# A change to a kernel

A Trainium2 kernel in raw Bass. Each change is traced through the code before it is run; then its result is given, and at the end why.

## The inputs

From the reference program:

~~~python
kernel_name = 'mk_xattn_ffn_d2_seqx_r8_6f5bc6'
~~~

The reference program's inputs, by name, type and shape:

~~~text
x: float32 [4, 256, 256]
ctx_2048: float32 [4, 512, 256]
mask_BxS2_ik0: int32 [4, 512]
L0_xattn_Wq: float32 [256, 256]
L0_xattn_bq: float32 [256]
L0_xattn_Wk: float32 [256, 256]
L0_xattn_bk: float32 [256]
L0_xattn_Wv: float32 [256, 256]
L0_xattn_bv: float32 [256]
L0_xattn_Wo: float32 [256, 256]
L0_xattn_bo: float32 [256]
L0_xattn_ln_gamma: float32 [256]
L0_xattn_ln_beta: float32 [256]
L0_xattn_residual_scale: float32 []
L0_ffn_w_router: float32 [8, 256]
L0_ffn_wg: float32 [8, 640, 256]
L0_ffn_wu: float32 [8, 640, 256]
L0_ffn_wd: float32 [8, 256, 640]
L0_ffn_sg: float32 [2, 640, 256]
L0_ffn_su: float32 [2, 640, 256]
L0_ffn_sd: float32 [2, 256, 640]
L1_xattn_Wq: float32 [256, 256]
L1_xattn_bq: float32 [256]
L1_xattn_Wkv: float32 [256, 512]
L1_xattn_bkv: float32 [512]
L1_xattn_Wp: float32 [256, 256]
L1_xattn_bp: float32 [256]
L1_ffn_Wr: float32 [256, 8]
L1_ffn_Wg: float32 [8, 256, 176]
L1_ffn_Wu: float32 [8, 256, 176]
L1_ffn_Wd: float32 [8, 176, 256]
L1_ffn_Sg: float32 [256, 704]
L1_ffn_Su: float32 [256, 704]
L1_ffn_Sd: float32 [704, 256]
L1_ffn_Wsg: float32 [256, 1]
~~~

## The kernel

This version passes the check below. Parts that the changes do not touch are left out, as marked.

~~~python
import math
from contextlib import ExitStack
import concourse.bass as bass
from concourse import mybir
F32 = mybir.dt.float32
F32R = mybir.dt.float32r
BF16 = mybir.dt.bfloat16
F16 = mybir.dt.float16
I32 = mybir.dt.int32
ALU = mybir.AluOpType
ACT = mybir.ActivationFunctionType
AX = mybir.AxisListType
P = 128
BATCH, SEQ, KEYS, D = 4, 256, 512, 256
H, HD = 16, 16
NT = BATCH * SEQ // P
NK = BATCH * KEYS // P
KT = KEYS // P
QT = SEQ // P
C = D // P
ROW = 32
EPS = 1e-5
SHIFT = 1280.0
MAGIC = 1.5 * 2.0 ** 23
# ... lines 25 to 35 left out
        self.ring, self.ahead, self.before, self.after = ring, ahead, before, after
        self.reach, self.last = ring // steps, NE + before + after - 1
# ... lines 38 to 47 left out
ROWS = {n: i * D for i, n in enumerate(("bv0", "bo0", "gamma", "beta", "bq1", "bk1", "bv1", "bp1"))}
def warm_up(pe, bank, lhs, rhs, matmuls=10):
    for _ in range(matmuls):
        pe.matmul(bank, lhs, rhs, start=True, stop=True)
# ... lines 52 to 55 left out
        self.eng, self.sh = eng, sh
    def __call__(self, ins):
        self.each((ins,))
    def each(self, instructions):
        for ins in instructions:
            self.sh.dve_steps += 1
            ins.then_inc(self.sh.dve_step, 1)
        self.eng.wait_ge(self.sh.dve_step, self.sh.dve_steps)
def transpose_split_pe(pe, sh, turn, source, banks, halves=(0, 1)):
    for half in halves:
# ... lines 66 to 71 left out
def transpose_split_act(act, sh, turn, banks, halves=(0, 1)):
    for half in halves:
# ... lines 74 to 78 left out
def transpose_split_dve(dve, sh, turn, banks, halves=(0, 1)):
    for half in halves:
# ... lines 81 to 85 left out
def three_pass(pe, out, lhs, rhs, start, stop, check=True):
    last = None
    for c in range(C):
        (l_hi, l_lo), (r_hi, r_lo) = lhs(c), rhs(c)
        for n, (a, b) in enumerate(((l_hi, r_hi), (l_hi, r_lo), (l_lo, r_hi))):
            last = pe.matmul(out, a, b, start=start and c == 0 and n == 0, stop=stop and c == C - 1 and n == 2,
                             skip_group_check=not check)
    return last
def weight(sh, name, c, lo=0, hi=None):
    at, cols = WEIGHTS[name]
    layer, at = (1, at - CUT) if at >= CUT else (0, at)
    a = at + c * cols + lo
    b = at + c * cols + (cols if hi is None else hi)
    return sh.w_hi[layer][:, a:b], sh.w_lo[layer][:, a:b]
# ... lines 100 to 116 left out
        def sb(name, shape, dt=F32):
            return ctx.enter_context(nc.sbuf_tensor(f"{name}_{tag}", shape, dt))
        self.sh, self.layer, self.experts = sh, layer, experts
        self.heads_turn, self.turn = (1, 2) if layer == 0 else (4, 5)
# ... lines 121 to 129 left out
        sh = self.sh
# ... lines 131 to 172 left out
        sh, at = self.sh, ROWS["beta" if self.layer == 0 else "bp1"]
# ... lines 174 to 176 left out
        own, at = slice(2 * pair, 2 * pair + 2), ROWS["gamma"]
# ... lines 178 to 182 left out
        tiles, own = range(half * NT // 2, (half + 1) * NT // 2), self.own(half)
# ... lines 184 to 187 left out
        own = self.own(half)
# ... lines 189 to 196 left out
        sh, delta = self.sh, self.delta
# ... lines 198 to 209 left out
        for half in range(2):
# ... lines 211 to 223 left out
        def sb(name, shape, dt=F32):
            return ctx.enter_context(nc.sbuf_tensor(f"{name}_{tag}", shape, dt))
        self.sh, self.router, self.experts = sh, router, experts
        self.turn, self.layer = (2, 0) if router == "r0" else (5, 1)
# ... lines 228 to 242 left out
        sh, cols = self.sh, slice(half * 512, (half + 1) * 512)
# ... lines 244 to 249 left out
        sh, wide = self.sh, self.wide
        logits_moved, logits_turned = sh.router[1:3]
        for half in range(2):
# ... lines 253 to 258 left out
        sh, rank, chosen = self.sh, self.rank, self.chosen
# ... lines 260 to 287 left out
        sh, router, layer, experts = self.sh, self.router, self.layer, self.experts
# ... lines 289 to 322 left out
        sh, experts, picks, parts, sums = self.sh, self.experts, self.picks, self.parts, self.sums
# ... lines 324 to 357 left out
def attention0_block(nc, sh, dram, sem):
    W = QT * P
# ... lines 360 to 362 left out
    flat_parts = {"flat_q": nc.dram_tensor("flat_q_halves", (2, 2, P, W), F32, kind="Internal").ap(),
                  "flat_k": nc.dram_tensor("flat_k_halves", (2, 2, P, KEYS), F32, kind="Internal").ap()}
    with ExitStack() as ctx:
        def sb(name, shape, dt=F32):
            return ctx.enter_context(nc.sbuf_tensor(name, shape, dt))
# ... lines 368 to 374 left out
        ctx_raw = sb("ctx_raw", [P, C, KEYS])
        ctx_hi, ctx_lo = sb("ctx_hi", [P, C, KEYS], F32R), sb("ctx_lo", [P, C, KEYS], F32R)
        flat_q = [sb(f"flat_q{i}", [P, W], F32R) for i in range(2)]
        flat_k = [sb(f"flat_k{i}", [P, KEYS], F32R) for i in range(2)]
        queries = [sb(f"queries{i}", [P, H // 2, W], F32R) for i in range(2)]
# ... lines 380 to 385 stand in the diff
        score = [ctx.enter_context(nc.psum_tensor(f"score0_{i}", [P, 4, W], F32)) for i in range(2)]
        out = [ctx.enter_context(nc.psum_tensor(f"out0_{i}", [P, 512], F32)) for i in range(2)]
        xt_banks = [score[n // 2][:, n % 2 * 2:n % 2 * 2 + 2, :].rearrange("p a n -> p (a n)") for n in range(4)]
        ctx_in, ctx_hi_done, ctx_split, clip_turn = sem("ctx_in"), sem("ctx_hi_done"), sem("ctx_split"), sem("clip_turn")
# ... lines 390 to 395 left out
        with nc.Block() as block:
            @block.sync
            def _(sp):
                sp.dma_start(sh.x[:, :, :], dram["x"]).then_inc(x_in, 16)
                sp.dma_start(weights_raw[:, 0:CUT], dram["weights"][:, 0:CUT]).then_inc(w0_in, 16)
                sp.dma_start(ctx_raw[:, :, :], dram["ctx"][0]).then_inc(ctx_in, 16)
                sp.dma_start(sh.rows[:, :], dram["rows"].to_broadcast([P, len(ROWS) * D])).then_inc(rows_in, 16)
                sp.dma_start(weights_raw[:, CUT:], dram["weights"][:, CUT:]).then_inc(w1_in, 16)
                def to_slots(n, half, turn):
# ... lines 405 to 413 left out
                    for slot in range(SLOTS):
                        for i in range(2):
                            rows = slice(slot * ROW + i * HD, slot * ROW + (i + 1) * HD)
                            sp.dma_start(queries[half][rows, i::2, :].bitcast(F32), flat_parts["flat_q"][half, slot // 2].rearrange(
                                "(k i d) n -> i d k n", i=2, d=HD)[i]).then_inc(slots_in[half], 16)
                    sp.wait_ge(flat_out[1], 32 * n + 32)
                    for slot in range(SLOTS):
                        rows = slice(slot * ROW, (slot + 1) * ROW)
                        sp.dma_start(keys[half][rows, :, :].bitcast(F32), flat_parts["flat_k"][half, slot % 2].rearrange(
                            "(k r) n -> r k n", r=ROW)).then_inc(slots_in[half], 16)
                def load_ctx(batch):
                    sp.wait_ge(ctx_split, batch)
                    sp.dma_start(ctx_raw[:, :, :], dram["ctx"][batch % BATCH]).then_inc(ctx_in, 16)
                sp.wait_ge(zeroed, 2)
# ... lines 428 to 433 stand in the diff
                    to_slots(2 * b + 3, 1, b + 1)
                to_slots(2 * BATCH - 2, 0, BATCH - 1)
# ... lines 436 to 438 left out
                sp.wait_ge(ctx_in, 16 * BATCH)
            @block.gpsimd
            def _(pool):
                pool.memset(sh.ident[:, :], 0.0).then_inc(pool_set, 1)
# ... lines 443 to 445 left out
                for i in range(2):
                    pool.memset(queries[i][:, :, :].bitcast(F32), 0.0).then_inc(zeroed, 1)
# ... lines 448 to 630 left out
            def _(dve):
# ... lines 632 to 637 left out
                def take_values(pair, count):
                    dve.wait_ge(v_done, count)
                    bias = sh.rows[:, ROWS["bv0"]:ROWS["bv0"] + D].rearrange("p (h d) -> p h d", h=H)
# ... lines 641 to 644 left out
                def finish(group, batch, quad):
                    dve.wait_ge(turn_done, group + 3)
                    turned = proj[1][:, 0:QT * P].rearrange("p (t h d) -> p t h d", t=QT, h=4)
# ... lines 648 to 677 left out
                for i in range(2):
                    dve.memset(values[:, 2 * i:2 * i + 2, :, HD:HD + 1], 1.0).then_inc(init, 1)
                dve.wait_ge(init, 5)
                dve.sem_inc(exp_done, 2)
                dve.sem_inc(pv_done, 2)
                dve.sem_inc(turn_free, 1)
# ... lines 684 to 688 left out
                dve.tensor_scalar(sh.exp_max[:, :, 0], mask_f[:, :], EXP_CLIP, EXP_FLOOR, ALU.mult,
                                  ALU.add).then_inc(mask_set, 1)
                dve.memset(sh.exp_min[:, :], EXP_FLOOR).then_inc(mask_set, 1)
                dve.wait_ge(rows_in, 16)
                take_values(0, 1)
# ... lines 694 to 699 stand in the diff
                        if more and g % 2:
                            low(2 * b + g // 2 + 2, g // 2)
                        if more and g == 3:
                            take_values(0, 2 * b + 3)
                        if g == 0:
                            take_values(1, 2 * b + 2)
                            if more:
                                dve.wait_ge(ctx_in, 16 * b + 32)
                                split(b + 1)
                        batch = b if g else (b + BATCH - 1) % BATCH
# ... lines 710 to 716 left out
class Experts:
    def __init__(self, nc, ctx, sem, ffn):
        w, S, tag = ffn.width, ffn.ring, ffn.name
        def sb(n, shape, dt=F32):
            return ctx.enter_context(nc.sbuf_tensor(f"{n}_{tag}", shape, dt))
# ... lines 722 to 724 left out
        self.hi = [sb(f"weights_hi{k}", [P, self.gu_cols + D], F32R) for k in range(S)]
        self.lo = [sb(f"weights_lo{k}", [P, self.gu_cols + D], F32R) for k in range(S)]
# ... lines 727 to 748 left out
def experts_block(nc, sh, dram, sem, own, tag_n, router, out=None, ctx_early=None):
    ffn = own.ffn
    w, K, S, L, tag = ffn.width, ffn.steps, ffn.ring, ffn.ahead, ffn.name
    HALF = NT * P // 2
    TH = NT // 2
# ... lines 754 to 762 left out
    with ExitStack() as ctx:
        def sb(n, shape, dt=F32):
            return ctx.enter_context(nc.sbuf_tensor(f"{n}_{tag}", shape, dt))
        raw, hi, lo = own.raw, own.hi, own.lo
# ... lines 767 to 776 left out
        gate = [ctx.enter_context(nc.psum_tensor(f"gate{i}_{tag}", [P, 512], F32)) for i in range(2)]
        up = [ctx.enter_context(nc.psum_tensor(f"up{i}_{tag}", [P, 512], F32)) for i in range(2)]
# ... lines 779 to 781 left out
        first = routing.layer == 0
        blank = rows_out[0][:, :, :].rearrange("p s d -> p (s d)")
        blank_set, rows_blank = (sem("blank_set"), sem("rows_blank")) if first else (None, None)
        pair, turn_bank, row_y = (gate[0], up[0], gate[1]), up[1], (y[2], y[3], y[0])
# ... lines 786 to 800 left out
        def nth(step, it=0):
# ... lines 802 to 1144 left out
                    mix(3)
                    dve.wait_ge(mixed, 8 * TQ)
def keys_queries1_block(nc, sh, dram, sem):
# ... lines 1148 to 1155 stand in the diff
            return ctx.enter_context(nc.sbuf_tensor(f"{n}_k1", shape, dt))
        ctx_hi, ctx_lo = sb("ctx_hi", [P, C, KEYS], F32R), sb("ctx_lo", [P, C, KEYS], F32R)
        ctx_raw = [sh.heads[:, b * NT // 2:(b + 1) * NT // 2, :].rearrange("p t d -> p (t d)").rearrange(
            "p (c n) -> p c n", c=C) for b in range(2)]
        room = sh.q_stack[:, :, :].rearrange("p a n -> p (a n)").bitcast(F32).rearrange("p (i n) -> p i n", i=4)
        keys, scaled, parts = (room[:, i, :].rearrange("p (h d) -> p h d", d=HD) for i in range(1, 4))
        stage, stage_int = sh.q_stage[:, 0:KH, :, :], sh.q_stage[:, KH:2 * KH, :, :]
# ... lines 1163 to 1193 stand in the diff
            def _(pool):
                def thrice(tile):
                    return tile[:, :].unsqueeze(2).to_broadcast([P, KH, 3])
                def inverse_parts(batch):
                    pool.wait_ge(inverse_ready, batch + 1)
                    pool.wait_ge(turned, batch * 2 * TB + 1)
                    pool.tensor_copy(stage_int[:, :, 3, 0:3], thrice(inverse)).then_inc(parts_set, 1)
                    pool.wait_ge(parts_set, 4 * batch + 5)
                    pool.tensor_tensor(rest[:, :], inverse[:, :], stage_int[:, :, 3, 0], ALU.subtract).then_inc(parts_set, 1)
                    pool.wait_ge(parts_set, 4 * batch + 6)
                    pool.tensor_copy(stage_int[:, :, 3, 3:6], thrice(rest)).then_inc(parts_set, 1)
                    pool.wait_ge(parts_set, 4 * batch + 7)
                    pool.tensor_tensor(stage_int[:, :, 3, 6:9], thrice(rest), stage_int[:, :, 3, 3:6],
                                       ALU.subtract).then_inc(parts_set, 1)
                pool.sem_inc(parts_set, 4)
# ... lines 1209 to 1211 left out
                for batch in range(1, BATCH):
                    pool.wait_ge(ctx_in, 16 * batch + 16)
                    pool.wait_ge(kv_done, KT * batch + 1)
                    pool.tensor_scalar(ctx_hi[:, :, :], ctx_raw[batch % 2], 1.0, 0.0, ALU.mult,
                                       ALU.add).then_inc(ctx_hi_done, 1)
                    pool.wait_ge(ctx_hi_done, batch + C)
                    pool.tensor_tensor(ctx_lo[:, :, :], ctx_raw[batch % 2], ctx_hi[:, :, :].bitcast(F32),
                                       ALU.subtract).then_inc(ctx_split, 1)
                    if batch == 1:
                        pool.memset(sh.v_int[:, :, :, HD:], 0.0).then_inc(stage_set, 1)
                    inverse_parts(batch - 1)
                inverse_parts(BATCH - 1)
                pool.wait_ge(stage_done, BATCH)
                pool.wait_ge(ints_staged, BATCH + 1)
                pool.memset(q_ints[:, :, 3, :], 0.0).then_inc(stage_set, 1)
                pool.wait_ge(v_most_ready, 1)
                pool.partition_all_reduce(sh.v_scale[:, :], sh.v_inverse[:, :], P, bass.bass_isa.ReduceOp.max).then_inc(
                    v_scale_step, 1)
                pool.wait_ge(v_scale_step, 1)
                pool.tensor_scalar(sh.v_scale[:, :], sh.v_scale[:, :], 1.0 / 127.0, 1e-8, ALU.mult,
                                   ALU.max).then_inc(v_scale_step, 1)
                pool.wait_ge(turned, TURNS + 1)
                pool.memset(sh.q_stage[:, :, 3, :], 0.0).then_inc(stage_set, 1)
                pool.wait_ge(stage_set, 5)
                pool.wait_ge(v_scale_step, 2)
            @block.tensor
            def _(pe):
                pe.sem_inc(kv_done, 1)
# ... lines 1240 to 1261 stand in the diff
                        add_bias(kv[:, t // 2, (t % 2) * D:(t % 2 + 1) * D], 0, D, t % 2 == 0)
                    for t in range(NT):
                        cols, out = slice(t * P, (t + 1) * P), kv[:, t // 2, (t % 2) * D:(t % 2 + 1) * D]
                        last = three_pass(pe, out, lambda c: (sh.xt_hi[:, c, cols], sh.xt_lo[:, c, cols]),
                                          lambda c: weight(sh, "q1", c), start=False, stop=True, check=False)
                        if t % 4 == 3:
                            last.then_inc(q_done, 1)
                def turn_keys(b):
                    pe.wait_ge(sh.lo_ready, 4 * 2 * C)
                    pe.wait_ge(stage_done, b + 1)
                    pe.wait_ge(ints_staged, b + 2)
                    pe.wait_ge(parts_set, 4 * b + 8)
                    for n in range(2 * TB):
                        pe.wait_ge(stacked, b * 2 * TB + n + 1)
# ... lines 1276 to 1286 stand in the diff
                    turn_keys(b)
# ... lines 1288 to 1299 stand in the diff
            @block.scalar
            def _(act):
# ... lines 1302 to 1319 stand in the diff
                    act.activation(stage_int[:, :, 0:3, :], scaled[:, :, :].unsqueeze(2).to_broadcast([P, KH, 3, HD]),
                                   ACT.Copy).then_inc(ints_staged, 1)
                    for n in range(2 * TB):
# ... lines 1323 to 1336 stand in the diff
                    return tile[:, :].unsqueeze(2).to_broadcast([P, KH, HD])
                def by_tile(tile):
                    return tile.rearrange("p (k h) d -> p k h d", k=KT)
                step = Chain(dve, sh)
                dve.sem_inc(ints_staged, 1)
# ... lines 1342 to 1354 stand in the diff
                        nonlocal n
                        n += 1
                        ins.then_inc(dve_step, 1)
                        dve.wait_ge(dve_step, b * STEPS + n)
                    dve.wait_ge(ints_staged, b + 1)
                    for half in range(2):
                        own = slice(half * KT // 2, (half + 1) * KT // 2)
                        dve.wait_ge(kv_done, b * KT + half * KT // 2 + KT // 2 + 1)
# ... lines 1363 to 1365 left out
                    dve.wait_ge(parts_set, 4 * b + 4)
                    key_step(dve.reciprocal(inverse[:, :], scale[:, :]))
                    dve.sem_inc(inverse_ready, 1)
                    dve.tensor_tensor(by_tile(scaled), kv_keys, by_tile(over(inverse)), ALU.mult).then_inc(kv_read, 1)
                    own = values[:, b * KT:(b + 1) * KT, :] if isinstance(b, int) else values[:, bass.ds(b * KT, KT), :]
                    dve.tensor_copy(own, kv[:, :, D:2 * D]).then_inc(kv_read, 1)
                    dve.wait_ge(kv_read, 2 * b + 4)
                    key_step(dve.tensor_scalar(scaled[:, :, :], scaled[:, :, :], MAGIC, -MAGIC, ALU.add, ALU.add))
                    dve.sem_inc(ints_ready, 1)
                    own = sh.k_scale[:, b * KT:(b + 1) * KT, :] if isinstance(b, int) else sh.k_scale[:, bass.ds(b * KT, KT), :]
                    key_step(dve.tensor_copy(own, scale[:, :].rearrange("p (k h) -> p k h", k=KT)))
                    key_step(dve.tensor_tensor(keys[:, :, :], scaled[:, :, :], over(scale), ALU.mult))
                    dve.wait_ge(turned, b * 2 * TB + 1)
                    key_step(dve.tensor_copy(stage[:, :, 0, :], keys[:, :, :]))
# ... lines 1380 to 1418 stand in the diff
    CHUNKS = NK
    UNITS = HALF * NK * P // 512
    STEPS = GROUPS * CHUNKS
    AHEAD = CHUNKS + 5
    QW = HALF * P
    EXPS, ROUNDED, SCORES = 4, 6, 3
    TURN_AT, OUT_AT, TAKE_AT = 14, 6, 1
    with ExitStack() as ctx:
        def sb(n, shape, dt=F32):
            return ctx.enter_context(nc.sbuf_tensor(f"{n}_a1", shape, dt))
        exps = [sh.exps[:, i, :, :] for i in range(EXPS)]
        rounded = [sb(f"rounded{i}", [P, 2, QW], F16) for i in range(ROUNDED - 2)]
        rounded += [sh.rows[:, i * QW:(i + 1) * QW].bitcast(F16).rearrange("p (h q) -> p h q", h=2) for i in range(2)]
        q_now = [sb(f"q_now{i}", [P, QW], BF16) for i in range(2)]
        most = [sb(f"most{i}", [P, HALF, 2, UNITS // HALF]) for i in range(2)]
# ... lines 1434 to 1439 left out
        look = [ctx.enter_context(nc.psum_tensor(f"look{i}", [P, 2, 512], F32)) for i in range(2)]
        score = [ctx.enter_context(nc.psum_tensor(f"score1_{i}", [P, 512], F32)) for i in range(SCORES)]
        out = ctx.enter_context(nc.psum_tensor("out1", [P, 512], F32))
        look_done, look_read, top_done, shift_set = (sem(f"{n}_a1") for n in ("look_done", "look_read", "top_done", "shift_set"))
        score_done, exp_done, round_done = sem("score_done_a1"), sem("exp_done_a1"), sem("round_done")
# ... lines 1445 to 1450 stand in the diff
            group, c = step // CHUNKS, step % CHUNKS
            if step + AHEAD < GROUPS * UNITS:
                if c == OUT_AT + 1 and group:
                    same_bank.add(len(fills))
# ... lines 1455 to 1460 left out
        place, bank_of, freed, last_in, now = {}, {}, {}, {}, 1
        for at, fill in enumerate(fills):
            now = now if at in same_bank else 1 - now
# ... lines 1464 to 1467 left out
        with nc.Block() as block:
            @block.tensor
            def _(pe):
                def look_scores(n, heads):
# ... lines 1472 to 1475 left out
                    for h in heads:
                        rows = slice(64 * h, 64 * h + 64)
                        last = pe.matmul(look[bank_of[fill]][:, h, :], sh.q_stack[rows, t * PAIRS + p, :],
# ... lines 1479 to 1484 stand in the diff
                    pe.wait_ge(shift_set, 6 * group + 6)
                    bank = look[bank_of[fill]][:, 0, 0:QW // 2].bitcast(BF16)
                    for t in range(HALF):
                        row = (half * HALF + t) * H + 2 * p
# ... lines 1489 to 1502 left out
                def scores(step, h):
# ... lines 1504 to 1508 left out
                    rows = slice(64 * h, 64 * h + 64)
                    pe.matmul(score[n % SCORES][:, :], sh.ki_stack[rows, group % PAIRS, c * P:(c + 1) * P],
                              q_now[group % 2][rows, :], start=True, stop=True).then_inc(score_done, 1)
                def sums(first, part):
# ... lines 1513 to 1516 left out
                    for i in range(2):
                        for h in range(2):
                            rows = slice((2 * i + h) * ROW, (2 * i + h + 1) * ROW)
# ... lines 1520 to 1523 left out
                def weigh(first):
                    group, c = first // CHUNKS, first % CHUNKS
                    pe.wait_ge(round_done, first + 2)
                    for shifted in (True, False) if c % 8 == 6 else (True,):
                        for i in range(2):
                            for h in range(2):
                                rows, head = slice((2 * i + h) * ROW, (2 * i + h + 1) * ROW), 2 * (group % PAIRS) + h
                                if not shifted:
                                    rows = slice(rows.start, rows.start + HD)
                                last = pe.matmul(out[rows, :],
                                                 sh.v_int[:, c + i, head, :] if shifted else v_sums[:, c // 8, i, head, :],
                                                 rounded[(first + i) % ROUNDED][:, h, :] if shifted else back[:, :],
                                                 start=False, stop=c == CHUNKS - 2 and not shifted, skip_group_check=True)
# ... lines 1537 to 1547 stand in the diff
                    if step < STEPS:
                        scores(step, 0)
                    if ahead:
                        look_scores(step + AHEAD, (1, 0))
                    if step < STEPS:
# ... lines 1553 to 1570 left out
            def _(pool):
                def set_shift(group):
                    p, half = pair_half(group)
                    rows = slice(half * HALF, (half + 1) * HALF)
                    stage = sh.q_stage[:, :, :, :].rearrange("p (t h) a d -> p t h a d", h=H)[
                        :, rows, 2 * p:2 * p + 2, 3, 0:9].rearrange("p t h (a b) -> p t h b a", b=3)
                    scale = sh.q_scale_neg[:, :, 0].rearrange("p (t h) -> p t h", h=H)[:, rows, 2 * p:2 * p + 2]
# ... lines 1578 to 1622 left out
                for step in range(STEPS):
# ... lines 1624 to 1626 left out
                    pool.tensor_scalar(rounded[step % ROUNDED][:, :, :], exps[step % EXPS][:, :, :], 1.0,
                                       -SHIFT if step // 2 % 2 else SHIFT, ALU.mult, ALU.add).then_inc(round_done, 1)
# ... lines 1629 to 1635 left out
            def _(act):
                act.wait_ge(init, 5)
                for i in range(KT):
                    own = sh.v_int[:, i * BATCH:(i + 1) * BATCH, :, 0:HD]
                    act.wait_ge(v_scaled, i + 1)
                    act.activation(own, sh.values[:, i * BATCH:(i + 1) * BATCH, :].rearrange(
# ... lines 1642 to 1647 stand in the diff
                    if step < STEPS:
                        if step >= EXPS:
                            act.wait_ge(sums_done, 2 * ((step - EXPS) // 2) + 2)
                            act.wait_ge(round_done, step - EXPS + 1)
                        for h in range(2):
                            act.wait_ge(score_done, 2 * step + h + 1)
                            act.activation(exps[step % EXPS][:, h, :], score[(2 * step + h) % SCORES][:, :], ACT.Exp,
                                           scale=sh.k_scale[:, c, 2 * (group % PAIRS) + h:2 * (group % PAIRS) + h + 1]
                                           ).then_inc(exp_done, 1)
                    if c == TAKE_AT and group >= 1:
# ... lines 1658 to 1660 left out
                        act.activation(taken[:, :], out[:, :], ACT.Copy).then_inc(out_taken, 1)
            @block.vector
            def _(dve):
# ... lines 1664 to 1681 left out
                def finish(group):
                    (p, half), at = pair_half(group), place["out", group]
                    got = look[bank_of["out", group]][:, 0, 0:2 * ROW * HALF].rearrange("p (t h d) -> p t h d", t=HALF, h=2)
# ... lines 1685 to 1706 left out
def build_program(nc, dram, out):
    with ExitStack() as ctx:
        def sb(name, shape, dt=F32):
            return ctx.enter_context(nc.sbuf_tensor(name, shape, dt))
        def sem(name):
            return ctx.enter_context(nc.semaphore(name))
        sh = Shared()
        sh.dve_step, sh.dve_steps = sem("dve_step"), 0
        sh.std_asked, sh.std_ready, sh.xn_ready, sh.turned, sh.hi_ready, sh.lo_ready = (
            sem(n) for n in ("std_asked", "std_ready", "xn_ready", "xn_turned", "hi_ready", "lo_ready"))
# ... lines 1717 to 1723 stand in the diff
        w1_hi, w1_lo = sb("w1_hi", [P, WCOLS - CUT], F32R), sb("w1_lo", [P, WCOLS - CUT], F32R)
        sh.xt_hi, sh.xt_lo = sb("xt_hi", [P, C, NT * P], F32R), sb("xt_lo", [P, C, NT * P], F32R)
        sh.rows, sh.rs, sh.rs_bo = sb("rows", [P, len(ROWS) * D]), sb("rs", [P, 1]), sb("rs_bo", [P, D])
        sh.bias_q0, sh.bias_k0 = sb("bias_q0", [P, C]), sb("bias_k0", [P, C])
        sh.exp_max, sh.exp_min = sb("exp_max", [P, NK, 1]), sb("exp_min", [P, 1])
        sh.ident, sh.ident_bf, sh.ident_half = sb("ident", [P, P]), sb("ident_bf", [P, P], BF16), sb("ident_half", [P, P], F16)
        sh.priority = sb("priority", [P, NE])
        sh.before_me, sh.all_ones = sb("before_me", [P, P], BF16), sb("all_ones", [P, P], BF16)
        sh.tile_no = sb("tile_no", [P, TILES])
        sh.rows_in = nc.dram_tensor("expert_rows_in", (TILES + 3, TILE // P, P, D), F32, kind="Internal").ap()
        sh.rows_out = nc.dram_tensor("expert_rows_out", (TILES + 1, TILE // P, P, D), F32, kind="Internal").ap()
# ... lines 1735 to 1741 left out
        with ExitStack() as second:
            def sb2(name, shape, dt=F32):
                return second.enter_context(nc.sbuf_tensor(name, shape, dt))
# ... lines 1745 to 1792 left out
def kernel(**inputs):
# ... lines 1794 to 1802 left out
    dram["flat_k"] = nc.dram_tensor("flat_k_parts", (2, P, KEYS), F32, kind="Internal").ap()
# ... lines 1804 to 1807 left out
~~~

## The check

Each version is built for the chip and then run in the instruction-level simulator with its race detector on. The run must end, and the outputs must be finite and agree with the reference within bounds. A version can fail by a data race, a semaphore race, a deadlock, NaN or inf, wrong values, a read of memory that it has not written, or a refusal by the build. The simulator fills memory that was never written with NaN and refuses most reads of bytes that still belong to an earlier tile.

## Change 1, to the kernel above

~~~diff
--- before.py
+++ after.py
@@ -380,6 +380,7 @@
         keys = [sb(f"keys{i}", [P, H // 4, KEYS], F32R) for i in range(2)]
         values = sb("values", [P, KT, H, ROW])
         exp_max_now = sb("exp_max_now", [P, KT])
+        bias_hi, bias_lo = sb("bias_hi", [1, 3 * D], F32R), sb("bias_lo", [1, 3 * D], F32R)
         probs = [sb(f"probs{i}", [P, 4, W]) for i in range(KT)]
         outs, recip = sb("outs0", [P, W]), sb("recip0", [P, QT, 4])
         proj = [ctx.enter_context(nc.psum_tensor(f"proj{i}", [P, 512], F32)) for i in range(2)]
@@ -428,6 +429,9 @@
                 to_slots(0, 0, None)
                 load_ctx(1)
                 to_slots(1, 1, None)
+                sp.wait_ge(sh.bias_moved, 2)
+                for i, part in enumerate((bias_hi, bias_lo)):
+                    sp.dma_start(sh.bias_rows[i:i + 1, :], part[:, :].bitcast(F32)).then_inc(sh.bias_moved, 16)
                 with sp.Fori(0, BATCH - 2) as b:
                     to_slots(2 * b + 2, 0, b + 1)
                     load_ctx(b + 2)
@@ -694,6 +698,10 @@
                 step(dve.tensor_scalar(sh.rs[:, :], sh.rs[:, :], 0.0, 0.3, ALU.max, ALU.min))
                 step(dve.tensor_scalar(sh.rs_bo[:, :], sh.rows[:, ROWS["bo0"]:ROWS["bo0"] + D], sh.rs[:, 0:1],
                                        None, ALU.mult))
+                bias = sh.rows[0:1, ROWS["bq1"]:ROWS["bq1"] + 3 * D]
+                dve.tensor_copy(bias_hi[:, :], bias).then_inc(sh.bias_moved, 1)
+                dve.wait_ge(sh.bias_moved, 1)
+                dve.tensor_tensor(bias_lo[:, :], bias, bias_hi[:, :].bitcast(F32), ALU.subtract).then_inc(sh.bias_moved, 1)
                 def batch_steps(b, more):
                     for g in range(QUADS):
                         group, par = QUADS * b + g, g % 2
@@ -1148,8 +1156,9 @@
     KH = KT * H
     TH = NT * H
     TB = H // 4
-    STEPS = 11
+    STEPS = 13
     TURNS = BATCH * 2 * TB
+    BANKS = 4
     QTURNS = TH // 16
     with ExitStack() as ctx:
         def sb(n, shape, dt=F32):
@@ -1163,31 +1172,36 @@
         scale, inverse, rest = sb("scale", [P, KH]), sb("inverse", [P, KH]), sb("rest", [P, KH])
         values = sh.values
         ones, bias_parts = sb("ones", [2, P], F32R), sb("bias_parts", [2, 3 * D], F32R)
-        bias = sh.rows[0:2, ROWS["bq1"]:ROWS["bq1"] + 3 * D]
-        queries = sh.heads[:, :, :].rearrange("p t (h d) -> p (t h) d", h=H)
+        most_now = sh.rows[:, 0:D]
+        heads_halves = [sh.heads[:, i * NT // 2:(i + 1) * NT // 2, :].rearrange("p t (h d) -> p (t h) d", h=H)
+                        for i in range(2)]
+        rounded = heads_halves
+        queries = sh.rows[:, 0:4 * D].rearrange("p (i d) -> p i d", d=HD), heads_halves[0]
         q_inverse = sb("q_inverse", [P, TH])
         q_ints = sh.q_stack[:, :, :].rearrange("p a (h x d) -> p (a h) x d", h=2, x=4)
         stats, aggr = sb("stats", [P, NT, 6]), sb("aggr", [P, NT, 2])
         rstd, xn, minus_mean = sb("rstd", [P, NT]), sh.values[:, NK - NT:NK, :], sb("minus_mean", [P, NT])
         kv = ctx.enter_context(nc.psum_tensor("kv", [P, KT, 2 * D], F32))
-        turn = [ctx.enter_context(nc.psum_tensor(f"turn{i}_k1", [P, 8 * P], BF16)) for i in range(2)]
-        xt_banks = [ctx.enter_context(nc.psum_tensor(f"xt_bank{n}_k1", [P, 512], F32)) for n in range(2)]
-        xt_banks += [tile[:, :].bitcast(F32) for tile in turn]
+        turn = [ctx.enter_context(nc.psum_tensor(f"turn{i}_k1", [P, 8 * P], BF16)) for i in range(BANKS)]
+        xt_banks = [tile[:, :].bitcast(F32) for tile in turn]
         kv_keys = kv[:, :, 0:D].rearrange("p k (h d) -> p k h d", d=HD)
         q_bank = kv[:, :, :].rearrange("p k (h d) -> p (k h) d", d=HD)
         ctx_in, ctx_hi_done, ctx_split = sh.ctx_in, sem("ctx_hi_k1"), sem("ctx_split_k1")
         kv_done, kv_read, dve_step = sem("kv_done"), sem("kv_read"), sem("dve_step_k1")
         ints_ready, ints_staged, stage_set = sem("ints_ready_k1"), sem("ints_staged_k1"), sem("stage_set")
         stage_done, turned, stacked = sem("stage_done_k1"), sem("turned_k1"), sem("stacked_k1")
-        inverse_ready, parts_set, bias_set, mean_ready = (
-            sem("inverse_ready"), sem("parts_set"), sem("bias_set"), sh.mean_ready)
-        q_done, q_read, staged, v_most_ready, v_scale_step = (
-            sem(n) for n in ("q_done", "q_read", "staged_q1", "v_most_ready", "v_scale_step"))
+        inverse_ready, parts_set, bias_moved, mean_ready = (
+            sem("inverse_ready"), sem("parts_set"), sh.bias_moved, sh.mean_ready)
+        q_done, q_rounded, staged, v_most_ready, v_scale_step = (
+            sem(n) for n in ("q_done", "q_rounded", "staged_q1", "v_most_ready", "v_scale_step"))
+        sh.query_turns = turned, stacked, q_ints, TURNS
         with nc.Block() as block:
             @block.sync
             def _(sp):
+                sp.wait_ge(bias_moved, 34)
+                sp.dma_start(bias_parts[:, :].bitcast(F32), sh.bias_rows).then_inc(bias_moved, 16)
                 for b in range(2, BATCH):
-                    sp.wait_ge(ctx_split, b - 1)
+                    sp.wait_ge(ctx_split, b)
                     sp.wait_ge(ctx_in, 16 * b)
                     sp.dma_start(ctx_raw[b % 2], dram["ctx"][b]).then_inc(ctx_in, 16)
             @block.gpsimd
@@ -1240,22 +1254,29 @@
                 pe.sem_inc(turned, 1)
                 def add_bias(out, lo, hi, start=True, stop=False):
                     return pe.matmul(out, ones[:, :], bias_parts[:, lo:hi], start=start, stop=stop, skip_group_check=True)
+                def project_first():
+                    pe.wait_ge(kv_read, 2)
+                    for c in range(C):
+                        pe.wait_ge(ctx_split, c + 1)
+                        hi, lo = weight(sh, "kv1", c)
+                        for kt in range(KT):
+                            rows = slice(kt * P, (kt + 1) * P)
+                            for n, (a, b) in enumerate(((ctx_hi, hi), (ctx_hi, lo), (ctx_lo, hi))):
+                                pe.matmul(kv[:, kt, :], a[:, c, rows], b, start=c == 0 and n == 0, stop=False,
+                                          skip_group_check=True)
+                            if c == C - 1:
+                                if kt == 0:
+                                    pe.wait_ge(bias_moved, 51)
+                                add_bias(kv[:, kt, :], D, 3 * D, start=False, stop=True).then_inc(kv_done, 1)
                 def project(batch):
-                    first = isinstance(batch, int)
-                    pe.wait_ge(ctx_split, batch + 1)
+                    pe.wait_ge(ctx_split, batch + 2)
                     pe.wait_ge(kv_read, 2 * batch + 2)
-                    if not first:
-                        for kt in range(KT):
-                            add_bias(kv[:, kt, :], D, 3 * D)
+                    for kt in range(KT):
+                        add_bias(kv[:, kt, :], D, 3 * D)
                     for kt in range(KT):
                         rows = slice(kt * P, (kt + 1) * P)
-                        last = three_pass(pe, kv[:, kt, :], lambda c: (ctx_hi[:, c, rows], ctx_lo[:, c, rows]),
-                                          lambda c: weight(sh, "kv1", c), start=first, stop=not first, check=False)
-                        if first and kt == 0:
-                            pe.wait_ge(bias_set, 4)
-                        if first:
-                            last = add_bias(kv[:, kt, :], D, 3 * D, start=False, stop=True)
-                        last.then_inc(kv_done, 1)
+                        three_pass(pe, kv[:, kt, :], lambda c: (ctx_hi[:, c, rows], ctx_lo[:, c, rows]),
+                                   lambda c: weight(sh, "kv1", c), start=False, stop=True, check=False).then_inc(kv_done, 1)
                 def project_queries():
                     pe.wait_ge(kv_read, 2 * BATCH + 2)
                     for t in range(NT):
@@ -1276,11 +1297,12 @@
                         for j in range(2 * KT):
                             hp, kt = 2 * (n % TB) + j // KT, j % KT
                             at = kt * H + 2 * hp
-                            last = pe.transpose(turn[n % 2][:, j * P:(j + 1) * P],
+                            last = pe.transpose(turn[n % BANKS][:, j * P:(j + 1) * P],
                                                 (stage, stage_int)[n // TB][:, at:at + 2, :, :].rearrange("p h a d -> p (h a d)"),
                                                 sh.ident_bf[:, :])
                         last.then_inc(turned, 1)
-                project(0)
+                warm_up(pe, xt_banks[3], sh.w_hi[1][:, 0:P], sh.w_hi[1][:, 0:2 * D], 6)
+                project_first()
                 transpose_split_pe(pe, sh, 3, xn, xt_banks)
                 with pe.Fori(0, BATCH - 1) as b:
                     project(b + 1)
@@ -1288,12 +1310,12 @@
                 project_queries()
                 turn_keys(BATCH - 1)
                 pe.wait_ge(stage_set, 4)
-                for n in range(QTURNS):
-                    pe.wait_ge(staged, n // (QTURNS // 2) + 1)
+                pe.wait_ge(staged, 1)
+                for n in range(QTURNS // 2):
                     pe.wait_ge(stacked, TURNS + n + 1)
                     for j in range(8):
                         pair = 8 * n + j
-                        last = pe.transpose(turn[n % 2][:, j * P:(j + 1) * P],
+                        last = pe.transpose(turn[n % BANKS][:, j * P:(j + 1) * P],
                                             q_ints[:, 2 * pair:2 * pair + 2, :, :].rearrange("p h a d -> p (h a d)"),
                                             sh.ident_bf[:, :])
                     last.then_inc(turned, 1)
@@ -1302,18 +1324,14 @@
                 act.wait_ge(ctx_in, 16)
                 for c in range(C):
                     act.activation(ctx_hi[:, c, :], ctx_raw[0][:, c, :], ACT.Copy).then_inc(ctx_hi_done, 1)
-                act.activation(ones[:, :], sh.ident[0:2, :], ACT.Copy, bias=1.0, scale=0.0).then_inc(bias_set, 1)
-                act.activation(bias_parts[:, :], bias, ACT.Copy).then_inc(bias_set, 1)
+                act.activation(ones[:, :], sh.ident[0:2, :], ACT.Copy, bias=1.0, scale=0.0).then_inc(bias_moved, 1)
                 norm_act(act, sh, 5, rstd)
                 act.wait_ge(mean_ready, 5)
                 for t in range(NT):
                     act.activation(xn[:, t, :], sh.x[:, t, :], ACT.Identity, scale=rstd[:, t:t + 1],
                                    bias=minus_mean[:, t:t + 1]).then_inc(sh.xn_ready, 1)
-                    if t == 0:
-                        act.wait_ge(bias_set, 3)
-                        act.activation(bias_parts[0:1, :], bias[0:1, :], ACT.Copy).then_inc(bias_set, 1)
                 transpose_split_act(act, sh, 3, xt_banks)
-                act.sem_inc(stacked, 2)
+                act.sem_inc(stacked, BANKS)
                 with act.Fori(0, BATCH) as b:
                     act.wait_ge(ints_ready, b + 1)
                     act.wait_ge(turned, b * 2 * TB + 1)
@@ -1323,14 +1341,20 @@
                         act.wait_ge(turned, b * 2 * TB + n + 2)
                         pair = 2 * (n % TB)
                         act.activation((sh.k_stack, sh.ki_stack)[n // TB][:, pair:pair + 2, bass.ds(b * KEYS, KEYS)],
-                                       turn[n % 2][:, :].rearrange("p (h k) -> p h k", h=2),
+                                       turn[n % BANKS][:, :].rearrange("p (h k) -> p h k", h=2),
                                        ACT.Copy).then_inc(stacked, 1)
-                act.wait_ge(ctx_split, BATCH)
-                for n in range(QTURNS):
-                    act.wait_ge(turned, TURNS + n + 2)
-                    act.activation(sh.q_stack[:, 8 * n:8 * n + 8, :], turn[n % 2][:, :].rearrange("p (h k) -> p h k", h=8),
-                                   ACT.Copy).then_inc(stacked, 1)
-                act.wait_ge(stacked, 2 + TURNS + QTURNS)
+                for half in range(2):
+                    act.wait_ge(q_rounded, half + 1)
+                    act.activation(q_ints[:, half * TH // 2:(half + 1) * TH // 2, 0:3, :],
+                                   rounded[half].unsqueeze(2).to_broadcast([P, TH // 2, 3, HD]), ACT.Copy).then_inc(staged, 1)
+                    if half == 0:
+                        for n in range(QTURNS // 2):
+                            act.wait_ge(turned, TURNS + n + 2)
+                            act.activation(sh.q_stack[:, 8 * n:8 * n + 8, :],
+                                           turn[n % BANKS][:, :].rearrange("p (h k) -> p h k", h=8),
+                                           ACT.Copy).then_inc(stacked, 1)
+                act.wait_ge(staged, 2)
+                act.wait_ge(stacked, BANKS + TURNS + QTURNS // 2)
             @block.vector
             def _(dve):
                 def over(tile):
@@ -1342,13 +1366,11 @@
                 dve.sem_inc(kv_read, 2)
                 for c in range(C):
                     dve.wait_ge(ctx_hi_done, c + 1)
-                    last = dve.tensor_tensor(ctx_lo[:, c, :], ctx_raw[0][:, c, :], ctx_hi[:, c, :].bitcast(F32), ALU.subtract)
-                last.then_inc(ctx_split, 1)
+                    dve.tensor_tensor(ctx_lo[:, c, :], ctx_raw[0][:, c, :], ctx_hi[:, c, :].bitcast(F32),
+                                      ALU.subtract).then_inc(ctx_split, 1)
                 norm_dve(dve, step, sh, 5, sh.x, stats, aggr, rstd)
                 dve.scalar_tensor_tensor(out=minus_mean[:, :], in0=aggr[:, :, 0], scalar=-1.0, in1=rstd[:, :],
                                          op0=ALU.mult, op1=ALU.mult).then_inc(mean_ready, 1)
-                dve.wait_ge(bias_set, 2)
-                dve.tensor_tensor(bias_parts[:, :], bias, bias_parts[:, :].bitcast(F32), ALU.subtract).then_inc(bias_set, 1)
                 def make_keys(b):
                     n = 0
                     def key_step(ins):
@@ -1380,39 +1402,56 @@
                     key_step(dve.tensor_tensor(parts[:, :, :], keys[:, :, :], stage[:, :, 0, :], ALU.subtract))
                     key_step(dve.tensor_copy(stage[:, :, 1, :], parts[:, :, :]))
                     key_step(dve.tensor_tensor(stage[:, :, 2, :], parts[:, :, :], stage[:, :, 1, :], ALU.subtract))
+                    dve.sem_inc(stage_done, 1)
+                    own = values[:, b * KT:(b + 1) * KT, :] if isinstance(b, int) else values[:, bass.ds(b * KT, KT), :]
+                    most = sh.v_inverse[:, :] if isinstance(b, int) else most_now
+                    key_step(dve.tensor_reduce(most, own.rearrange("p k j -> p j k"), AX.X, ALU.max,
+                                               apply_absolute_value=True))
+                    key_step(dve.tensor_tensor(sh.v_inverse[:, :], sh.v_inverse[:, :], most, ALU.max))
                     assert n == STEPS
-                    dve.sem_inc(stage_done, 1)
                 make_keys(0)
                 transpose_split_dve(dve, sh, 3, xt_banks)
                 with dve.Fori(1, BATCH) as b:
                     make_keys(b)
-                dve.tensor_reduce(sh.v_inverse[:, :], values[:, :, :].rearrange("p k j -> p j k"), AX.X, ALU.max,
-                                  apply_absolute_value=True).then_inc(v_most_ready, 1)
+                dve.sem_inc(v_most_ready, 1)
                 dve.wait_ge(ints_staged, BATCH + 1)
-                dve.wait_ge(ctx_split, BATCH)
-                for half in range(2):
+                dve.wait_ge(ctx_split, BATCH + 1)
+                def half_of(half):
                     own = slice(half * TH // 2, (half + 1) * TH // 2)
-                    got, q_scale = q_bank[:, own, :], sh.q_scale[:, own, 0]
+                    return own, sh.q_scale[:, own, 0]
+                def round_queries(half):
+                    own, q_scale = half_of(half)
+                    got, now = q_bank[:, own, :], rounded[half]
                     dve.wait_ge(q_done, half + 1)
                     step(dve.tensor_reduce(q_scale, got, AX.X, ALU.max, apply_absolute_value=True))
                     step(dve.tensor_scalar(q_scale, q_scale, HD ** -0.5 / 127.0, 1e-8, ALU.mult, ALU.max))
                     step(dve.reciprocal(q_inverse[:, own], q_scale))
                     step(dve.tensor_scalar(q_inverse[:, own], q_inverse[:, own], HD ** -0.5, None, ALU.mult))
-                    now, parts_now = queries[:, own, :], sh.q_stage[:, own, :, :]
                     step(dve.tensor_tensor(now, got, q_inverse[:, own].unsqueeze(2).to_broadcast([P, TH // 2, HD]), ALU.mult))
-                    step.each(dve.tensor_scalar(q_ints[:, own, part, :], now, MAGIC, -MAGIC, ALU.add, ALU.add)
-                              for part in range(3))
-                    dve.sem_inc(staged, 1)
                     step(dve.tensor_scalar(now, now, MAGIC, -MAGIC, ALU.add, ALU.add))
-                    step(dve.tensor_tensor(now, now, q_scale.unsqueeze(2).to_broadcast([P, TH // 2, HD]), ALU.mult))
-                    dve.wait_ge(turned, TURNS + 1)
+                    dve.sem_inc(q_rounded, 1)
+                def scale_queries(half):
+                    own, q_scale = half_of(half)
+                    step(dve.tensor_tensor(queries[half], rounded[half],
+                                           q_scale.unsqueeze(2).to_broadcast([P, TH // 2, HD]), ALU.mult))
+                def split_queries(half):
+                    own, now = half_of(half)[0], queries[half]
+                    parts_now = sh.q_stage[:, own, :, :]
                     step(dve.tensor_copy(parts_now[:, :, 0, :], now))
                     step(dve.tensor_tensor(now, now, parts_now[:, :, 0, :], ALU.subtract))
                     step(dve.tensor_copy(parts_now[:, :, 1, :], now))
                     step(dve.tensor_tensor(parts_now[:, :, 2, :], now, parts_now[:, :, 1, :], ALU.subtract))
+                round_queries(0)
+                scale_queries(0)
+                round_queries(1)
+                dve.wait_ge(turned, TURNS + 1)
+                split_queries(0)
+                dve.wait_ge(staged, 1)
+                scale_queries(1)
                 step(dve.tensor_scalar(sh.q_scale_neg[:, :, 0], sh.q_scale[:, :, 0], -1.0, None, ALU.mult))
                 dve.wait_ge(v_scale_step, 2)
                 step(dve.reciprocal(sh.v_inverse[:, :], sh.v_scale[:, :]))
+                split_queries(1)
 def attention1_block(nc, sh, sem):
     PAIRS, HALF = H // 2, NT // 2
     GROUPS = 2 * PAIRS
@@ -1445,6 +1484,10 @@
         sums_done, pv_done, out_taken, heads_done, scaled = (
             sem(f"{n}_a1") for n in ("sums_done", "pv_done", "out_taken", "heads_done", "scaled"))
         init, recip_done = sem("init_a1"), sem("recip_done_a1")
+        turned, stacked, q_ints, key_turns = sh.query_turns
+        query_bank = [tile[:, :].bitcast(BF16) for tile in score]
+        TURNS_AT = (2, 4, 6, 8)
+        stacked_last = 4 + key_turns + 2 * len(TURNS_AT)
         fills = [("look", n) for n in range(UNITS)] + [("turn", 0)] + [("look", n) for n in range(UNITS, AHEAD)]
         same_bank = set()
         for step in range(STEPS):
@@ -1479,6 +1522,14 @@
                                          sh.k_stack[rows, p, kc * 512:(kc + 1) * 512], start=True, stop=True)
                     if len(heads) == 2 or heads[0] == 0:
                         last.then_inc(look_done, 1)
+                def turn_second_half(i):
+                    pe.wait_ge(stacked, stacked_last - 2 * len(TURNS_AT) + i + 1 + len(TURNS_AT) - SCORES)
+                    for j in range(8):
+                        pair = 8 * (len(TURNS_AT) + i) + j
+                        last = pe.transpose(query_bank[i % SCORES][:, j * P:(j + 1) * P],
+                                            q_ints[:, 2 * pair:2 * pair + 2, :, :].rearrange("p h a d -> p (h a d)"),
+                                            sh.ident_bf[:, :])
+                    last.then_inc(turned, 1)
                 def turn_queries(group):
                     (p, half), fill = pair_half(group), ("turn", group)
                     pe.wait_ge(look_read, freed[fill])
@@ -1537,11 +1588,14 @@
                     last.then_inc(pv_done, 1)
                 for n in range(UNITS):
                     look_scores(n, (1, 0))
+                    if n in TURNS_AT:
+                        turn_second_half(TURNS_AT.index(n))
                 for n in range(UNITS, AHEAD):
                     if n == UNITS:
                         turn_queries(0)
                     look_scores(n, (1, 0))
                 pe.wait_ge(init, 10)
+                pe.wait_ge(stacked, stacked_last)
                 for step in range(STEPS + 4):
                     group, c = step // CHUNKS, step % CHUNKS
                     ahead = step + AHEAD < GROUPS * UNITS
@@ -1642,6 +1696,11 @@
                         "p k (h d) -> p k h d", h=H), ACT.Identity, bias=v_shift[:, 0:1]).then_inc(v_offset, 1)
                     act.wait_ge(v_offset, i + 1)
                     act.activation(own, own, ACT.Identity, bias=v_shift[:, 1:2]).then_inc(v_ready, 1)
+                    n = len(TURNS_AT) + i
+                    act.wait_ge(turned, key_turns + n + 2)
+                    act.activation(sh.q_stack[:, 8 * n:8 * n + 8, :],
+                                   query_bank[i % SCORES].rearrange("p (h k) -> p h k", h=8),
+                                   ACT.Copy).then_inc(stacked, 1)
                 act.wait_ge(init, 10)
                 for step in range(STEPS + TAKE_AT + 1):
                     group, c = step // CHUNKS, step % CHUNKS
@@ -1717,7 +1776,8 @@
         sh.router = [sem(n) for n in ("logits_ready", "logits_moved", "logits_turned", "exp_asked", "exp_ready",
                                       "chosen_ready", "rank_ready")]
         sh.places = [sem(n) for n in ("rank_read", "placed", "tiles_known")]
-        sh.mean_ready, sh.ctx_in = sem("mean_ready"), sem("ctx_in_k1")
+        sh.mean_ready, sh.ctx_in, sh.bias_moved = sem("mean_ready"), sem("ctx_in_k1"), sem("bias_moved")
+        sh.bias_rows = nc.dram_tensor("bias_rows", (2, 3 * D), F32, kind="Internal").ap()
         sh.projected = sem("out_done"), sem("row_added")
         sh.fetched = [sem(f"fetched{q}") for q in range(4)]
         sh.x, sh.heads = sb("x", [P, NT, D]), sb("heads", [P, NT, D])
~~~

### Trace

1. Inventory.
   - attention0: adds `bias_hi`, `bias_lo` [1,768]. DVE splits the bias with two +1 on `bias_moved`, and SP stores both rows to DRAM `bias_rows` (+32).
   - k1 setup: `STEPS` 13, `BANKS` 4, `xt_banks` all alias `turn`, and `queries`/`rounded`/`most_now` alias `sh.rows` and `sh.heads`.
   - k1 SP: reload of `bias_parts`, and the ctx wait becomes `b`.
   - k1 PE: warm-up, `project_first`, `project` waiting on batch+2, four-bank turns, and only half of the query turns.
   - k1 ACT: stages `q_ints` and copies half the stack.
   - k1 DVE: values maximum per batch, and a reordered query chain.
   - attention1: four query turns through the `score` banks, with ACT copies.
   - build: one semaphore and one DRAM tensor.

2. Space. The two rows take 768·4·2 = 6144 bytes per partition in attention0. Several allocations are left out, so the total cannot be formed. PSUM in k1 is kv 4 + turn 4 = 8 banks, as 4+2+2 was before. In attention1, 4+3+1 = 8 and nothing is added.

3. Bias values. DVE has passed `wait_ge(rows_in, 16)`. It writes hi, waits for 1, then writes lo; SP waits for 2. Row 0 is hi and row 1 is lo, and `ones` has two rows, so hi+lo is added as before. Columns bq1, bk1, bv1 are the same 3·D.

4. `bias_moved` counts: 2, then two DMAs to 34, reload to 50, ACT `ones` 51. Can ACT's +1 stand in for part of the wait at 34? In completion increments of 16, the set without one DMA holds at most 2+16+1 = 19. Counted by SDMA engine, 2+31+1 = 34 is arithmetically possible, if one engine were still unfinished a whole experts block later. No printed wait excludes that. The wait at 51 needs all increments, so PE sees both `ones` and `bias_parts`.

5. Lifetime of `bias_hi`/`bias_lo`. No line in attention0 waits for 34, and the tensors are freed when that block ends. Could a later tensor be written while the DMA still reads? SP issues further DMAs behind them on its own queue (`to_slots`), counted on `slots_in`, whose data the keys and queries need. The Trainium skill's DMA page says that a later completion on one engine's queue guarantees an earlier descriptor has finished reading, and that the semaphore increment is strongly ordered after earlier writes. The slot loads start with 16 or 32 partitions on the SBUF side, and their DRAM side outer dims are 16 and 32, so k=16 covers every engine. The reads are therefore finished once those counts are seen. This rests on queue order and not on a direct wait; it remains the weakest edge.

6. `ctx_split`. Batch 0 gives C=2, and batches 1..3 give one each, total 5. PE: c=0 waits 1, c=1 waits 2, batch 1 waits 3, batch 3 waits 5. SP: b=2 waits 2 (both halves of batch 0 split), b=3 waits 3 (batch 1 split). Pool cannot add early, since it waits for `kv_done` ≥ 5, which follows `project_first`. DVE waits for 5 before writing `heads`, which closes reuse of `ctx_raw`.

7. `project_first`. Each kt is one bank of `kv`. `start` is set only at c=0, n=0, so the c=1 products and the bias accumulate. `kv_done` is 1+4 after the last kt, which is the count Pool and DVE use.

8. Turn banks. `stacked` begins at 4. Fill f waits for f+1, so reads 0..f-4 are done. f=0 needs 1, f=4 needs 5, f=31 needs 32, query n=3 needs 36 = 4+32. A batch has 8 fills, so n%4 stays aligned. The first key turn waits `lo_ready` ≥ 16, which covers the split readers of the same banks. The warm-up writes `xt_banks[3]` before PE itself uses it, and reads already split layer-1 weights.

9. Per-batch maximum. Two key steps make 11+2 = 13. Batch 0 writes `v_inverse`; others write `most_now` and merge. `kv_read` ≥ 2b+4 has closed the values write. `stage_done` now precedes these steps, but the stage-2 step has already been waited for. The last key step is waited for before `v_most_ready`.

10. Does `sh.rows[:, 0:4*D]` destroy needed constants? It covers bv0, bo0, gamma, beta. bq1 onward starts at 4·D and bp1 at 7·D. attention1 reuses the same 1024 columns as `rounded`, so these rows are dead there. The shape is 1024/16 = 64 = TH/2.

11. Query chain. `rounded[0]`, `rounded[1]` are the two halves of `heads`. scale 0 reads `rounded[0]` into rows. `queries[1]` is `heads_halves[0]`; its overwrite follows `wait_ge(staged, 1)`, when ACT has read `rounded[0]`. `rounded[1]` is only read by ACT and DVE after rounding. `split_queries(0)` follows `turned` ≥ 33, so key transposes no longer read `q_stage`. Integers up to 127 are exact in bf16.

12. `q_ints` aliases the `room` that held keys, scaled, parts. ACT's write follows `q_rounded`, which DVE posts after all its key steps and after `ints_staged` ≥ 5. Pool's part-3 memset reaches `stage_set` 4 before PE turns. ACT overwrites a=8n..8n+7 only after `turned` 32+n+2. Final waits: `staged` 2, `stacked` 4+32+4 = 40.

13. attention1 counts. `turned` enters at 1+32+4 = 37, and i=0 makes 38 = 32+4+2. `stacked_last` is 44; PE waits 38+i, so i=3 needs 41, the copy of bank 0's first fill. Pairs 32+8i+j match rows 8(4+i). Early looks of group 0 use t<4, a<32; group 1 should be the next pair of the same half, judging by `group % PAIRS`. Scores start after 44, so no `score` bank is shared then.

14. Can PE at unit 8 and ACT block one another? ACT's i=0 copy follows `v_scaled` 1. Its producer is left out. If it sat behind look unit 9 or later there would be a cycle; no printed line shows that, and the first looks plus i=0..2 do not depend on ACT.

15. Weighing. Counts, banks and aliases agree in the changed code. The riskiest new access is SP's read of `bias_hi` and `bias_lo` surviving the block; the later counted DMAs on the same queue close it, less firmly than a direct wait. A data race there is the main alternative. The forecast is a pass with moderate confidence.

Verdict before the run: it passes the check (chance of passing: 62 in 100).

### Result

The version failed with a semaphore race.

~~~text
SemaphoreRace: Activation (I-4456) increments semaphore 119:bias_moved from 50 to 51 and is not ordered after SP (I-3997)'s wait for it >= 34, which can be met by SP (I-101) (incremented it to 18), SP (I-102) (incremented it to 34) and also by SP (I-101) (incremented it to 18), SP (I-102) (incremented it to 34) and this update: on hardware the wait may pass after either.
~~~

## Trying a fix

Step 4 found this: the message's 50 to 51 is ACT's `ones` increment, and its 18 and 34 are the two stores that SP counts. The repair orders `ones` after SP's wait; waiting in attention0 also settles step 5's source reads.

~~~diff
--- before.py
+++ after.py
@@ -442,4 +442,5 @@
                     sp.wait_ge(slots_in[half], 16 * COPIES * BATCH)
                 sp.wait_ge(ctx_in, 16 * BATCH)
+                sp.wait_ge(sh.bias_moved, 34)
             @block.gpsimd
             def _(pool):
@@ -1199,5 +1200,4 @@
             @block.sync
             def _(sp):
-                sp.wait_ge(bias_moved, 34)
                 sp.dma_start(bias_parts[:, :].bitcast(F32), sh.bias_rows).then_inc(bias_moved, 16)
                 for b in range(2, BATCH):
~~~

SP now waits for 34 in attention0, before `bias_hi` and `bias_lo` are freed. The end of that block likely orders every later ACT increment after it, and SP's program order keeps the reload behind that wait, and so behind the stores. PE's 51 still needs all increments, and no space or semaphore is added. The stores are issued well before the new wait, so it cannot block. The remaining risk is a hidden fault in the reordered queries or attention1's turns. Chance of passing: 79 in 100.

The patched version passed the check.

The run confirms that the moved wait passes the check; the patched version was not run on a chip. It cures the fault: SP's wait is over before ACT's increment can be made, given the ordering at the block's end, which the forecast guessed at as "likely" from left-out lines. It gives up a little freedom, as attention0's block now lasts until both stores have landed. The run did not test separately whether step 5's reads needed this wait. By the same rule, an ACT wait for 34 ahead of the `ones` increment, or a separate semaphore for `ones`, would also remove the fault.

## Why change 1 failed

For a wait for at least a count, an increment it did not count is safe only when ordered after the wait or after the increments it counted, or when it cannot help to reach the threshold while a counted increment is still missing. ACT's increment for `ones` was ordered after neither SP's wait for 34 nor the two stores which that wait counts, and the message reports that it may help to meet the wait. Before the change, a separate `bias_set` with no DMA share on it protected these lines. Harm on a chip is unclear: later slot loads on SP's queue suggest the stores landed earlier, but not all deciding waits and block boundaries are printed.

The trace in hindsight. The forecast was wrong. Step 4 did the deciding arithmetic, followed it with "No printed wait excludes that", and then moved on to the wait at 51. It had softened the finding with the remark that an engine would have to be unfinished "a whole experts block later", which lets elapsed time stand in for an ordering edge. The printed ACT lines show only `act.wait_ge(ctx_in, 16)` ahead of the increment, which was enough to forecast a semaphore race.

Step 15 is false where it says "Counts, banks and aliases agree in the changed code". It drops step 4's open point and names a data race as the main alternative. That concern, from step 5, was about the lifetime of `bias_hi` and `bias_lo`. The failing run's message named no such race, and the patched version puts a direct wait there, so its pass does not show whether queue order alone would have been enough.

To carry over. When a semaphore has more than one source of increments, check for each wait for at least a count that every increment it does not count is ordered after the wait or after the increments it counts. If one is ordered after neither, count whether it can help to reach the threshold while a counted increment is still missing. A DMA's increment can arrive in parts, and the fact that it was issued long before is not an ordering.
